# A change to a kernel

A Trainium2 kernel in Tile for eight cores. Each change is traced through the code before it is run; then its result is given, and at the end why.

## The inputs

From the reference program:

~~~python
kernel_name = 'mk_seq_postln_d1_jaxref_r8_59decb'
_drawn_inputs = setup_float32
def setup_float32(seed: int=0):
    np.random.seed(seed)
    _w = jnp.asarray
    def _L0_attn_setup():
        import jax, jax.numpy as jnp
        import numpy as np
        B, T, D = (2, 256, 512)
        H, KVH = (32, 8)
        HD = D // H
        key = jax.random.key(0)
        ks = jax.random.split(key, 5)
        s = 0.02
        return {'x': jax.random.normal(ks[0], (B, T, D), dtype=jnp.float32), 'Wq': jax.random.normal(ks[1], (D, D), dtype=jnp.float32) * s, 'bq': jnp.zeros((D,), dtype=jnp.float32), 'Wk': jax.random.normal(ks[2], (D, KVH * HD), dtype=jnp.float32) * s, 'bk': jnp.zeros((KVH * HD,), dtype=jnp.float32), 'Wv': jax.random.normal(ks[3], (D, KVH * HD), dtype=jnp.float32) * s, 'bv': jnp.zeros((KVH * HD,), dtype=jnp.float32), 'Wo': jax.random.normal(ks[4], (D, D), dtype=jnp.float32) * s, 'bo': jnp.zeros((D,), dtype=jnp.float32)}
    _L0_attn_in = _L0_attn_setup()
    def _L0_ffn_setup():
        import jax, jax.numpy as jnp
        import numpy as np
        HIDDEN = 512
        INTER = 1376
        def _ternary_quantize(w):
            scale = jnp.mean(jnp.abs(w))
            return jnp.clip(jnp.round(w / scale), -1.0, 1.0) * scale
        key = jax.random.key(0)
        kx, kg, ku, kd = jax.random.split(key, 4)
        x = jax.random.normal(kx, (2, 256, HIDDEN), dtype=jnp.float32)
        w_gate = _ternary_quantize(jax.random.normal(kg, (INTER, HIDDEN), dtype=jnp.float32) * 0.02)
        w_up = _ternary_quantize(jax.random.normal(ku, (INTER, HIDDEN), dtype=jnp.float32) * 0.02)
        w_down = _ternary_quantize(jax.random.normal(kd, (HIDDEN, INTER), dtype=jnp.float32) * 0.02)
        return {'x': x, 'w_gate': w_gate, 'w_up': w_up, 'w_down': w_down}
    _L0_ffn_in = _L0_ffn_setup()
    _d = {'L0_attn_x': _L0_attn_in['x'], 'L0_attn_Wq': _L0_attn_in['Wq'], 'L0_attn_bq': _L0_attn_in['bq'], 'L0_attn_Wk': _L0_attn_in['Wk'], 'L0_attn_bk': _L0_attn_in['bk'], 'L0_attn_Wv': _L0_attn_in['Wv'], 'L0_attn_bv': _L0_attn_in['bv'], 'L0_attn_Wo': _L0_attn_in['Wo'], 'L0_attn_bo': _L0_attn_in['bo'], 'L0_ffn_w_gate': _L0_ffn_in['w_gate'], 'L0_ffn_w_up': _L0_ffn_in['w_up'], 'L0_ffn_w_down': _L0_ffn_in['w_down']}
    _x0 = _d['L0_attn_x']
    _d['L0_attn_x'] = jax.random.normal(jax.random.fold_in(jax.random.key(0), 1), (4, 256, 512), dtype=_x0.dtype)
    del _x0
    return _d
def setup_float32(seed=0):
    import zlib
    import numpy as np
    out = dict(_drawn_inputs(seed))
    spreads = {'L0_attn_bq': (0.0, 0.8),
     'L0_attn_bk': (0.0, 0.8),
     'L0_attn_bv': (0.0, 0.1),
     'L0_attn_bo': (0.0, 0.1)}
    factors = {'L0_attn_Wq': 8.0, 'L0_attn_Wk': 8.0}
    for name, (base, spread) in spreads.items():
        noise = np.random.default_rng([zlib.crc32(name.encode()), seed]).standard_normal(out[name].shape)
        drawn = base * np.exp(spread * noise) if base else spread * noise
        out[name] = jnp.asarray(drawn.astype(out[name].dtype))
    for name, factor in factors.items():
        out[name] = (out[name] * factor).astype(out[name].dtype)
    return out
def setup_inputs():
    return {k: jnp.asarray(v).astype(jnp.bfloat16) for k, v in setup_float32(0).items()}
~~~

## The kernel

This version passes the check below.

~~~python
from concourse import mybir
import concourse.bass as bass
from concourse.replica_groups import PhysicalAddress, get_dma_mask_from_physical, logical_to_physical_core_id
A = mybir.ActivationFunctionType
ALU = mybir.AluOpType
AX = mybir.AxisListType
BF = mybir.dt.bfloat16
F32 = mybir.dt.float32
I8 = mybir.dt.int8
I16 = mybir.dt.int16
NEG = -1.0e30
EPS = 1e-5
C = 0.5 - 2.0 ** -16
ALL = ("core_a", "core_b", "hbm")
def input_shard_spec():
    return {
        "L0_attn_x": (("core_a", "core_b"), None, None),
        "L0_ffn_w_gate": (ALL, None),
        "L0_ffn_w_up": (ALL, None),
        "L0_ffn_w_down": (ALL, None),
    }
def route(arm, rank):
    chip = arm.logical - arm.logical % 8
    phys = logical_to_physical_core_id(chip + rank, arm.node_id_4)
    return PhysicalAddress.from_phys(phys), get_dma_mask_from_physical(arm.pa.phys, phys)
class InOrder:
    def __init__(self, tc, eng):
        self.tc, self.eng = tc, eng
    def __getattr__(self, name):
        fn = getattr(self.eng, name)
        def call(*args, **kw):
            return self.tc.keep_in_program_order(fn(*args, **kw))
        return call
def kernel(tc, ins, outs):
    nc = tc.nc
    x = ins["L0_attn_x"]
    out = outs[0]
    sp, pe, act, dve, pool = (InOrder(tc, e) for e in (nc.sync, nc.tensor, nc.scalar, nc.vector, nc.gpsimd))
    with tc.sbuf_pool(name="sb", bufs=1) as sb, tc.psum_pool(name="ps", bufs=1) as ps:
        def psa(name, dt=F32, shape=(128, 512)):
            return ps.tile(list(shape), dt, name=name, tag="a", bufs=3)
        def psb(name, dt=F32, shape=(128, 512)):
            return ps.tile(list(shape), dt, name=name, tag="b", bufs=1)
        def psd(name, dt=F32, shape=(128, 2, 512)):
            return ps.tile(list(shape), dt, name=name, tag="d", bufs=1)
        def psc(name, dt=F32, shape=(128, 512)):
            return ps.tile(list(shape), dt, name=name, tag="c", bufs=2)
        zz = sb.tile([128, 128], BF, name="zz")
        dve.memset(zz[:], 0.0)
        brow = sb.tile([128, 1024], BF, name="brow")
        dve.tensor_copy(out=brow[:].rearrange("p (a c) -> p a c", c=128),
                        in_=zz[:].unsqueeze(1).broadcast_to([128, 8, 128]))
        wide = sb.tile([128, 384], BF, name="wide")
        dve.memset(wide[:], 0.0)
        ident = wide[:, 128:256]
        ones = sb.tile([128, 256], BF, name="ones")
        dve.memset(ones[:], 1.0)
        mske = sb.tile([128, 2], F32, name="mske")
        dve.memset(mske[:, 0:1], 0.0)
        dve.memset(mske[:, 1:2], 0.25)
        for T in range(4):
            dve.memset(mske[32 * T:32 * T + 16, 0:1], 0.25)
            dve.memset(mske[32 * T:32 * T + 16, 1:2], 0.0)
        epsc = sb.tile([128, 1], F32, name="epsc")
        dve.memset(epsc[:], EPS)
        pid_dv = nc.vector.partition_id()
        pid_pe = nc.tensor.partition_id()
        ppe = nc.tensor.snap(pid_pe % 2)
        xt = sb.tile([128, 2, 512], BF, name="xt")
        xv = x[0].rearrange("(t p) d -> t p d", p=128)
        sp.dma_start(out=xt[:, 0], in_=xv[0])
        act.dma_start(out=xt[:, 1], in_=xv[1])
        warm = sb.tile([128, 1], F32, name="warm")
        act.activation(out=warm[:], in_=zz[:, 0:1], func=A.Exp)
        wk = sb.tile([128, 4, 128], BF, name="wk")
        sp.dma_start(out=wk[:], in_=ins["L0_attn_Wk"].rearrange("(p k) c -> p k c", k=4))
        wq = sb.tile([128, 2, 2, 512], BF, name="wq")
        wqv = ins["L0_attn_Wq"].rearrange("(p h k) c -> h p k c", h=2, k=2)
        sp.dma_start(out=wq[:, 0], in_=wqv[0])
        sp.dma_start(out=wq[:, 1], in_=wqv[1])
        wv = sb.tile([128, 4, 128], BF, name="wv")
        sp.dma_start(out=wv[:], in_=ins["L0_attn_Wv"].rearrange("(p k) c -> p k c", k=4))
        def bias(name, lo, n, eng=sp):
            eng.dma_start(out=brow[0:1, lo:lo + n], in_=ins[name].rearrange("(o c) -> o c", o=1))
        bias("L0_attn_bk", 256, 128, act)
        act.dma_start(out=brow[0:2, 0:256].rearrange("e (g d) -> e g d", g=16),
                      in_=ins["L0_attn_bq"].rearrange("(g e d) -> e g d", g=16, e=2))
        wgn = sb.tile([128, 2, 512], BF, name="wgn")
        wun = sb.tile([128, 2, 512], BF, name="wun")
        for wn, key in ((wgn, "L0_ffn_w_gate"), (wun, "L0_ffn_w_up")):
            sp.dma_start(out=wn[0:86], in_=ins[key].rearrange("(s p) h -> p s h", s=2))
        bias("L0_attn_bv", 384, 128)
        bias("L0_attn_bo", 512, 512)
        wdn = sb.tile([128, 768], BF, name="wdn")
        sp.dma_start(out=wdn[0:64, :], in_=ins["L0_ffn_w_down"][:, 0:768])
        sp.dma_start(out=wdn[64:128, 0:736], in_=ins["L0_ffn_w_down"][:, 640:1376])
        wo = sb.tile([128, 4, 512], BF, name="wo")
        for j in range(4):
            sp.dma_start(out=wo[:, j, :], in_=ins["L0_attn_Wo"].rearrange("(g j d) c -> j g d c", g=8, j=4)[j])
        pool.affine_select(out=ident, in_=zz[:], compare_op=ALU.not_equal, fill=1.0,
                           base=0, pattern=[[-1, 128]], channel_multiplier=1)
        pair = sb.tile([128, 2, 128], BF, name="pair")
        pool.affine_select(out=pair[:], in_=zz[:].unsqueeze(1).broadcast_to([128, 2, 128]),
                           compare_op=ALU.not_equal, fill=1.0,
                           base=0, pattern=[[-1, 2], [0, 128]], channel_multiplier=1)
        ipat = sb.tile([128, 2, 4, 32], BF, name="ipat")
        pool.affine_select(out=ipat[:], in_=zz[:].rearrange("p (j r) -> p j r", j=4).unsqueeze(1)
                           .broadcast_to([128, 2, 4, 32]), compare_op=ALU.not_equal, fill=1.0,
                           base=-64, pattern=[[-32, 2], [0, 4], [-1, 32]], channel_multiplier=1)
        strips = sb.tile([64, 2, 128], BF, name="strips")
        pool.affine_select(out=strips[:], in_=zz[0:64].unsqueeze(1).broadcast_to([64, 2, 128]),
                           compare_op=ALU.is_ge, fill=NEG,
                           base=0, pattern=[[1, 2], [-1, 128]], channel_multiplier=2)
        sel = sb.tile([64, 2, 128], BF, name="sel")
        pool.affine_select(out=sel[:], in_=zz[0:64].unsqueeze(1).broadcast_to([64, 2, 128]),
                           compare_op=ALU.not_equal, fill=-1.0,
                           base=-32, pattern=[[-1, 2], [0, 128]], channel_multiplier=1)
        ST = sb.tile([128, 3, 3, 2, 128], BF, name="ST")
        MV = sb.tile([128, 4, 4, 128], BF, name="MV")
        MP = sb.tile([128, 2, 4, 128], BF, name="MP")
        dve.tensor_copy(out=MV[:].rearrange("p t (c b) q -> p (t c) (b q)", c=2),
                        in_=ipat[:].rearrange("p b j r -> p (b j r)").unsqueeze(1).broadcast_to([128, 8, 256]))
        pool.memset(ST[64:128, 0, 2], 0.0)
        pool.memset(MP[:, 0], 0.0)
        def strips_to(T):
            dve.tensor_copy(out=ST[64:128, T, 0:2].rearrange("p b c k -> p (b c) k"),
                            in_=strips[:, bass.ds(pid_dv % 2, 1), :].broadcast_to([64, 4, 128]))
        def sel_to(eng, T):
            eng.tensor_copy(out=ST[0:64, T].rearrange("p b c k -> p b (c k)"),
                            in_=sel[:].rearrange("p c k -> p (c k)").unsqueeze(1).broadcast_to([64, 3, 256]))
        strips_to(0)
        sel_to(dve, 0)
        vaug = sb.tile([128, 2, 8, 17], BF, name="vaug")
        dve.memset(vaug[:, :, :, 16:17], 1.0)
        gT = sb.tile([128, 4, 8, 172], BF, name="gT")
        uT = sb.tile([128, 4, 8, 172], BF, name="uT")
        dT = sb.tile([128, 8, 11, 64], BF, name="dT")
        every = sb.tile([128, 8, 512], BF, name="every")
        mg = sb.tile([128, 4, 172], BF, name="mg")
        mu = sb.tile([128, 4, 172], BF, name="mu")
        md = sb.tile([128, 11, 64], BF, name="md")
        dve.memset(md[96:128, 10, :], 0.0)
        def dummy(tile, n):
            for _ in range(n):
                pe.matmul(tile[:], lhsT=zz[:], rhs=zz[:].unsqueeze(1).broadcast_to([128, 4, 128]), start=True, stop=True)
        with tc.collective(replica_groups=[list(range(8))], sems=10,
                           shared_outs=[gT[:], uT[:], dT[:], every[:]]) as cc:
            wm = psb("wm")
            dummy(wm, 3)
            pxs = [psc("px", BF, (128, 4, 128)) for _ in range(2)]
            for t in range(2):
                for k in range(4):
                    pe.transpose(pxs[t][:, k, :], xt[:, t, :].rearrange("p (c k) -> p k c", k=4)[:, k, :], ident)
            dummy(wm, 1)
            xT = sb.tile([128, 4, 256], BF, name="xT")
            act.copy(out=xT[:, :, 0:128], in_=pxs[0][:])
            dve.tensor_copy(out=xT[:, :, 128:256], in_=pxs[1][:])
            pqs = [psa("pq", F32, (128, 2, 128)) for _ in range(2)]
            pk = psa("pk", F32, (128, 2, 128))
            for t in range(2):
                for k in range(4):
                    pe.matmul(pk[:, t], lhsT=wk[:, k, :], rhs=xT[:, k, 128 * t:128 * t + 128],
                              start=(t == 0 and k == 0), stop=False)
            pe.matmul(pk[:].rearrange("p t k -> p (t k)"), lhsT=brow[:, 256:384], rhs=ones[:], start=False, stop=True)
            wqr = sb.tile([128, 4, 4, 8, 16], BF, name="wqr")
            def reorder(eng, k):
                eng.tensor_copy(out=wqr[:, k], in_=wq[:, k // 2, k % 2, :].rearrange("p (g j d) -> p j g d", g=8, j=4))
            reorder(dve, 0)
            reorder(dve, 1)
            bqr = sb.tile([128, 2, 8, 16], BF, name="bqr")
            dve.tensor_copy(out=bqr[:], in_=brow[:, 0:256].rearrange("p (g i d) -> p i g d", g=8, i=2))
            reorder(dve, 2)
            reorder(dve, 3)
            for slot in (1, 2):
                pool.tensor_copy(out=ST[:, slot], in_=ST[:, 0])
            pool.memset(MP[:, 1], 0.0)
            keo = sb.tile([128, 3, 2, 128], BF, name="keo")
            ksb = sb.tile([128, 2, 128], BF, name="ksb")
            act.copy(out=ksb[:], in_=pk[:])
            for a in range(2):
                m = mske[0:32, a:a + 1]
                dve.tensor_scalar(out=ST[0:32, 0, 0, a], in0=ksb[0:32, 0], scalar1=m, scalar2=None, op0=ALU.mult)
                act.activation(out=ST[0:32, 0, 1, a], in_=ksb[0:32, 1], func=A.Copy, scale=m)
            dve.tensor_copy(out=ST[0:32, 0, 2], in_=ST[0:32, 0, 0])
            for a in range(2):
                m = mske[:, a:a + 1]
                pool.tensor_scalar(out=keo[:, 0:2, a], in0=ksb[:], scalar1=m, scalar2=0.0, op0=ALU.mult, op1=ALU.add)
            pool.tensor_copy(out=keo[:, 2], in_=keo[:, 0])
            def st_k(eng, T):
                eng.tensor_copy(out=ST[0:32, T % 3].rearrange("p t a k -> p (t a k)"),
                                in_=keo[32 * T:32 * T + 32].rearrange("p t a k -> p (t a k)"))
            def q_part(k):
                for j in range(4):
                    pe.matmul(pqs[j // 2][:, j % 2, :], lhsT=wqr[:, k, j].rearrange("p g d -> p (g d)"),
                              rhs=xT[:, k, bass.ds(ppe, 128, step=2)], start=False, stop=(k == 3 and j % 2 == 1))
            for i, pq in enumerate(pqs):
                pe.matmul(pq[:], lhsT=bqr[:, i].rearrange("p g d -> p (g d)"), rhs=pair[:], start=True, stop=False)
            q_part(0)
            q_part(1)
            q_part(2)
            q_part(3)
            qsb = sb.tile([128, 4, 4, 32], BF, name="qsb")
            qo = qsb[:].rearrange("p b j r -> p j b r")
            m0 = MV[0:32, 0].rearrange("p b (j r) -> p j b r", j=4)
            dve.tensor_copy(out=m0[:, 0:2], in_=pqs[0][0:32].rearrange("p j (b r) -> p j b r", b=4))
            act.copy(out=m0[:, 2:4], in_=pqs[1][0:32].rearrange("p j (b r) -> p j b r", b=4))
            dve.tensor_copy(out=qo[:, 0:2], in_=pqs[0][:].rearrange("p j (b r) -> p j b r", b=4))
            act.copy(out=qo[:, 2:4], in_=pqs[1][:].rearrange("p j (b r) -> p j b r", b=4))
            def mv_q(eng, T):
                eng.tensor_copy(out=MV[0:32, T], in_=qsb[32 * T:32 * T + 32].rearrange("p b j r -> p b (j r)"))
            st_k(pool, 1)
            mv_q(pool, 1)
            st_k(pool, 2)
            mv_q(pool, 2)
            def vals(t):
                pv = psc("pv", F32, (128, 128))
                for k in range(4):
                    pe.matmul(pv[:], lhsT=xT[:, k, 128 * t:128 * t + 128], rhs=wv[:, k, :], start=(k == 0), stop=False)
                pe.matmul(pv[:], lhsT=ones[:, 0:128], rhs=brow[:, 384:512], start=False, stop=True)
                return pv
            def vals_copy(t, pv):
                act.copy(out=vaug[:, t, :, 0:16], in_=pv[:].rearrange("p (g d) -> p g d", g=8))
            incs = []
            def ffn_shard(wn, tile):
                for k in range(4):
                    for s in range(2):
                        pe.transpose(tile[:, k, 86 * s:86 * s + 86], wn[0:86, s, 128 * k:128 * k + 128],
                                     ident[0:86, 0:86])
            def ffn_send(mine, dst, sem, tile):
                act.copy(out=mine[:], in_=tile[:])
                incs.append(cc.remote_dma_broadcast_einops(dst[:], mine[:], remote_sem=cc.sems[sem],
                                                           repeat="R p k f -> S p k R f"))
            def down_shard():
                pwd = psd("pwd", BF, (128, 6, 2, 64))
                for c in range(6):
                    n = 128 if c < 5 else 96
                    pe.transpose(pwd[0:n, c].rearrange("p a h -> p (a h)"), wdn[:, 128 * c:128 * c + n], ident)
                return pwd
            def down_send(pwd):
                dve.tensor_scalar(out=md[:, 0:10, :].rearrange("p (a c) h -> p c a h", a=2), in0=pwd[:, 0:5],
                                  scalar1=128.0, scalar2=None, op0=ALU.mult)
                dve.tensor_scalar(out=md[0:96, 10, :], in0=pwd[0:96, 5, 1], scalar1=128.0, scalar2=None, op0=ALU.mult)
                incs.append(cc.remote_dma_broadcast_einops(dT[:].rearrange("p r a h -> p r (a h)"),
                                                           md[:].rearrange("p a h -> p (a h)"),
                                                           remote_sem=cc.sems[2], repeat="R p f -> S p R f"))
            on = sb.tile([128, 4, 8, 16], BF, name="on")
            live = {}
            srcs = {}
            def scores(T, b):
                S, M = ST[:, T % 3], MV[:, T]
                w = 64 if b % 2 == 0 else 128
                if b == 0:
                    srcs[T] = [psa("s01")]
                s = srcs[T][0] if b < 2 else psa("s")
                if b < 2:
                    sv = s[:, 128 * b:128 * b + 2 * w].rearrange("p (a k) -> p a k", a=2)
                    pe.matmul(sv, lhsT=M[:, b, :], rhs=S[:, 0, :, 0:w], start=True, stop=True)
                else:
                    sv = s[:, 0:256 + 2 * w].rearrange("p (a k) -> p a k", a=2)
                    pe.matmul(sv[:, :, 0:128], lhsT=M[:, b, :], rhs=S[:, 2], start=True, stop=True)
                    pe.matmul(sv[:, :, 128:128 + w], lhsT=M[:, b, :], rhs=S[:, 1, :, 0:w], start=True, stop=True)
                srcs[T].append(sv)
            def reduce_max(T, b):
                dve.tensor_reduce(out=MP[:, T % 2, b, 32:34], in_=srcs[T][1 + b], axis=AX.X, op=ALU.max)
            def maxrows(T, half):
                if half == 0:
                    live[T, "pm"] = psc("pm", BF, (128, 4, 128))
                pm = live[T, "pm"][:, 2 * half:2 * half + 2]
                for b in range(2):
                    pe.transpose(pm[:, b, :], MP[:, T % 2, 2 * half + b, :], ident)
                (dve.tensor_copy if T == 3 and half else act.copy)(
                    out=MV[32:34, T, 2 * half:2 * half + 2], in_=pm[32:34])
            def scores_t(T, var, par_out):
                lo = 0 if var == 0 else 2
                for par in range(2):
                    pe.matmul(par_out[:, par], lhsT=ST[:, T % 3, var, par, :], rhs=MV[:, T, lo:lo + 2, :],
                              start=True, stop=True)
            def upper(T):
                st = psb("st", F32, (128, 2, 2, 128))
                scores_t(T, 0, st)
                pt = sb.tile([128, 2, 2, 128], BF, name="pt", bufs=3)
                act.activation(out=pt[:], in_=st[:], func=A.Exp)
                live[T, 0] = pt
            def lower(T):
                st = psd("st2", F32, (128, 2, 2, 2, 128))
                scores_t(T, 2, st[:, 0])
                scores_t(T, 1, st[:, 1])
                live[T, "st"] = st
            def lower_exp(T):
                pt = sb.tile([128, 2, 2, 2, 128], BF, name="pt2", bufs=3)
                act.activation(out=pt[:].rearrange("p v a b q -> p (v a b q)"),
                               in_=live[T, "st"][:].rearrange("p v a b q -> p (v a b q)"), func=A.Exp)
                live[T, 2], live[T, 1] = pt[:, 0], pt[:, 1]
            def last_lower(T):
                for var in (2, 1):
                    st = psa("st3", F32, (128, 2, 2, 128))
                    scores_t(T, var, st)
                    pt = sb.tile([128, 2, 2, 128], BF, name="pt", bufs=3)
                    act.activation(out=pt[:], in_=st[:], func=A.Exp)
                    live[T, var] = pt
            def values(T):
                p0, p2, p1 = (live[T, var] for var in (0, 2, 1))
                o = psc("o", F32, (128, 4, 2, 17))
                for b in range(4):
                    for par in range(2):
                        g = 2 * T + par
                        pe.matmul(o[:, b, par, :], lhsT=(p0, p2)[b // 2][:, par, b % 2, :], rhs=vaug[:, 0, g, :],
                                  start=True, stop=(b < 2))
                        if b >= 2:
                            pe.matmul(o[:, b, par, :], lhsT=p1[:, par, b - 2, :], rhs=vaug[:, 1, g, :],
                                      start=False, stop=True)
                live[T, "o"] = o
            def reciprocal(T):
                rec = sb.tile([128, 4, 2, 1], F32, name="rec", bufs=2)
                dve.reciprocal(out=rec[:], in_=live[T, "o"][:, :, :, 16:17])
                live[T, "rec"] = rec
            def normalize(T):
                dve.tensor_tensor(out=on[:, :, 2 * T:2 * T + 2, :], in0=live[T, "o"][:, :, :, 0:16],
                                  in1=live[T, "rec"][:].broadcast_to([128, 4, 2, 16]), op=ALU.mult)
            pwg = psb("pwg", BF, (128, 4, 172))
            pwu = psd("pwu", BF, (128, 4, 172))
            ffn_shard(wgn, pwg)
            ffn_shard(wun, pwu)
            ffn_send(mg, gT, 0, pwg)
            ffn_send(mu, uT, 1, pwu)
            for b in range(4):
                scores(0, b)
            for b in range(2):
                reduce_max(0, b)
            for b in range(2):
                reduce_max(0, 2 + b)
            pv0 = vals(0)
            maxrows(0, 0)
            vals_copy(0, pv0)
            upper(0)
            scores(1, 0)
            scores(1, 1)
            for b in range(2):
                reduce_max(1, b)
            pv1 = vals(1)
            maxrows(0, 1)
            vals_copy(1, pv1)
            scores(1, 2)
            scores(1, 3)
            for T in range(4):
                if T < 3:
                    for b in range(2):
                        reduce_max(T + 1, 2 + b)
                if T < 3:
                    maxrows(T + 1, 0)
                    lower(T)
                    lower_exp(T)
                else:
                    last_lower(T)
                if T:
                    values(T - 1)
                    if T == 3:
                        down_send(down_shard())
                    reciprocal(T - 1)
                if T < 2:
                    scores(T + 2, 0)
                    scores(T + 2, 1)
                    reduce_max(T + 2, 0)
                if T:
                    normalize(T - 1)
                if T < 2:
                    reduce_max(T + 2, 1)
                if T < 3:
                    maxrows(T + 1, 1)
                    upper(T + 1)
                if T < 2:
                    scores(T + 2, 2)
                    scores(T + 2, 3)
                if T == 0:
                    st_k(pool, 3)
                    mv_q(pool, 3)
            values(3)
            reciprocal(3)
            normalize(3)
            wm3 = psa("wm3")
            pys = [psa("py", F32, (128, 256)) for _ in range(2)]
            for h in range(2):
                cs = slice(256 * h, 256 * h + 256)
                pe.matmul(pys[h][:], lhsT=ones[:, 0:128], rhs=brow[:, 512 + 256 * h:768 + 256 * h], start=True, stop=False)
                for t in range(2):
                    pe.matmul(pys[h][:], lhsT=wide[:, bass.ds(ppe + 128 * (1 - t), 128, step=2)], rhs=xt[:, t, cs],
                              start=False, stop=False)
            act.activation(out=warm[:], in_=epsc[:], func=A.Sqrt)
            oT = sb.tile([128, 4, 4, 32], BF, name="oT")
            for hb in range(2):
                pot = psc("pot", BF, (128, 2, 4, 32))
                for b in (2 * hb, 2 * hb + 1):
                    pe.transpose(pot[:, b % 2].rearrange("p j r -> p (j r)"),
                                 on[:, b].rearrange("p g d -> p (g d)"), ident)
                (dve.tensor_copy if hb == 0 else act.copy)(out=oT[:, :, 2 * hb:2 * hb + 2, :],
                                                           in_=pot[:].rearrange("p b j r -> p j b r"))
            dummy(wm3, 1)
            for h in range(2):
                for j in range(4):
                    pe.matmul(pys[h][:], lhsT=oT[:, j].rearrange("p b r -> p (b r)"),
                              rhs=wo[:, j, 256 * h:256 * h + 256], start=False, stop=(j == 3))
            dummy(wm3, 7)
            def layernorm(srcs, dst, nm, order=None):
                stt = sb.tile([128, 2, 6], F32, name=nm + "s")
                for h in (order or (0, 1)):
                    dve.bn_stats(out=stt[:, h, :], in_=srcs[h])
                mv = sb.tile([128, 2], F32, name=nm + "m")
                dve.bn_aggr(out=mv[:], in_=stt[:])
                sd = sb.tile([128, 1], F32, name=nm + "d")
                act.activation(out=sd[:], in_=mv[:, 1:2], func=A.Sqrt, bias=epsc[:])
                cen = sb.tile([128, 256], F32, name=nm + "c")
                dve.tensor_scalar(out=cen[:], in0=srcs[1], scalar1=mv[:, 0:1], scalar2=None, op0=ALU.subtract)
                rs = sb.tile([128, 1], F32, name=nm + "r")
                dve.reciprocal(out=rs[:], in_=sd[:])
                act.activation(out=dst[:, 256:512], in_=cen[:], func=A.Copy, scale=rs[:])
                dve.tensor_scalar(out=dst[:, 0:256], in0=srcs[0], scalar1=mv[:, 0:1], scalar2=rs[:],
                                  op0=ALU.subtract, op1=ALU.mult)
            x1 = sb.tile([128, 512], BF, name="x1")
            layernorm([pys[0][:], pys[1][:]], x1, "l1")
            x1T = sb.tile([128, 4, 128], BF, name="x1T")
            for h in range(2):
                px1 = psc("px1", BF, (128, 2, 128))
                for k in range(2):
                    pe.transpose(px1[:, k, :], x1[:, 256 * h + 128 * k:256 * h + 128 * k + 128], ident)
                dve.tensor_copy(out=x1T[:, 2 * h:2 * h + 2], in_=px1[:])
            act.activation(out=warm[:], in_=zz[:, 0:1], func=A.Silu)
            for s, dst in ((0, gT), (1, uT), (2, dT)):
                cc.wait_inc(cc.sems[s], incs[s], acquire=[dst[:]])
            gv = gT[:].rearrange("p k r f -> p k (r f)")
            uv = uT[:].rearrange("p k r f -> p k (r f)")
            iq = sb.tile([128, 11, 128], BF, name="iq")
            pds = []
            groups = [(0, 4), (4, 4), (8, 2), (10, 1)]
            st8 = {}
            def gate_up(gi):
                g0, n = groups[gi]
                if gi == 2:
                    pg = psd("pg", F32, (128, 2, 4, 128))[:, 0, 0:n]
                else:
                    pg = (psb if gi == 0 else psa)("pg", F32, (128, n, 128))
                pu = (psb if gi == 2 else psa)("pu", F32, (128, n, 128))
                m = 128 if g0 < 10 else 96
                for pw, wv_ in ((pg, gv), (pu, uv)):
                    for q in range(n):
                        a = g0 + q
                        for k in range(4):
                            pe.matmul(pw[0:m, q, :], lhsT=wv_[:, k, 128 * a:128 * a + m], rhs=x1T[:, k, :],
                                      start=(k == 0), stop=(k == 3))
                st8[gi] = pg, pu
            def silu(gi):
                g0, n = groups[gi]
                m = 128 if g0 < 10 else 96
                pg, pu = st8[gi]
                sg = sb.tile([128, n, 128], F32, name="sg", tag="sg", bufs=3)
                act.activation(out=sg[0:m], in_=pg[0:m], func=A.Silu, scale=1.0 / 128.0)
                st8[gi] = sg, pu
            def inter(gi):
                g0, n = groups[gi]
                m = 128 if g0 < 10 else 96
                sg, pu = st8[gi]
                v = sb.tile([128, n, 128], F32, name="v", tag="v", bufs=3)
                dve.tensor_tensor(out=v[0:m], in0=sg[0:m], in1=pu[0:m], op=ALU.mult)
                st8[gi] = v
            def sign(gi):
                g0, n = groups[gi]
                m = 128 if g0 < 10 else 96
                v = st8[gi]
                s = sb.tile([128, n, 128], F32, name="s", tag="s", bufs=3)
                act.activation(out=s[0:m], in_=v[0:m], func=A.Sign)
                st8[gi] = v, s
            def quant(gi):
                g0, n = groups[gi]
                m = 128 if g0 < 10 else 96
                v, s = st8[gi]
                w = sb.tile([128, n, 128], I16, name="w", tag="w", bufs=2)
                dve.scalar_tensor_tensor(out=w[0:m], in0=s[0:m], scalar=-C, in1=v[0:m], op0=ALU.mult, op1=ALU.add)
                return w
            def clip(gi, w):
                g0, n = groups[gi]
                m = 128 if g0 < 10 else 96
                dve.tensor_scalar(out=iq[0:m, g0:g0 + n], in0=w[0:m], scalar1=127.0, scalar2=-128.0,
                                  op0=ALU.min, op1=ALU.max)
            def down(gi, halves):
                g0, n = groups[gi]
                for h in halves:
                    for a in range(g0, g0 + n):
                        m = 128 if a < 10 else 96
                        pe.matmul(pds[h][:], lhsT=iq[0:m, a, :], rhs=dT[0:m, 4 * h:4 * h + 4, a, :],
                                  start=(a == 0), stop=(a == 10))
            for gi in range(4):
                gate_up(gi)
            pds.extend(psc("pd", F32, (128, 256)) for _ in range(2))
            silu(0)
            inter(0)
            sign(0)
            silu(1)
            w0 = quant(0)
            inter(1)
            clip(0, w0)
            silu(2)
            inter(2)
            sign(1)
            clip(1, quant(1))
            sign(2)
            silu(3)
            inter(3)
            clip(2, quant(2))
            sign(3)
            clip(3, quant(3))
            down(0, (0, 1))
            down(1, (0, 1))
            for h in range(2):
                down(2, (h,))
                down(3, (h,))
            signs, y2s, cs = [], [], []
            for h in range(2):
                s = sb.tile([128, 256], F32, name=f"ds{h}")
                act.activation(out=s[:], in_=pds[h][:], func=A.Sign)
                signs.append(s)
            for h in range(2):
                w = sb.tile([128, 256], I8, name=f"dw{h}")
                dve.scalar_tensor_tensor(out=w[:], in0=signs[h][:], scalar=-C, in1=pds[h][:], op0=ALU.mult, op1=ALU.add)
                y2 = sb.tile([128, 256], F32, name=f"y2{h}")
                (pool, dve)[h].tensor_tensor(out=y2[:], in0=w[:], in1=x1[:, 256 * h:256 * h + 256], op=ALU.add)
                y2s.append(y2[:])
            act.activation(out=warm[:], in_=epsc[:], func=A.Sqrt)
            mine = sb.tile([128, 512], BF, name="mine")
            layernorm(y2s, mine, "l2")
            for arm in tc.SwitchCoreId([mybir.EngineType.Pool, mybir.EngineType.SP, mybir.EngineType.Activation], n=256):
                rank = arm.logical % 8
                if rank:
                    pa, mask = route(arm, 0)
                    cc.remote_dma(every[:, rank, :], mine[:], remote_sem=cc.sems[2 + rank],
                                  pid=pa.pnc, routing_id=pa.rid, dma_engine_mask=mask)
                else:
                    rows = out.rearrange("b (i s) d -> b s i d", s=2)
                    nc.sync.dma_start(out=rows[0, 0], in_=mine[:])
                    for q, r in enumerate((1, 2, 4, 5, 6, 3, 7)):
                        pr, _ = route(arm, r)
                        inc = get_dma_mask_from_physical(pr.phys, arm.pa.phys).bit_count()
                        cc.wait_inc(cc.sems[2 + r], inc, acquire=[every[:, r, :]])
                        (nc.sync, nc.scalar)[q % 2].dma_start(out=rows[r // 2, r % 2], in_=every[:, r, :])
~~~

## The check

Each version is built for the chip and then run in the instruction-level simulator with its race detector on. The run must end, and the outputs must be finite and agree with the reference within bounds. A version can fail by a data race, a semaphore race, a deadlock, NaN or inf, wrong values, a read of memory that it has not written, or a refusal by the build. The simulator fills memory that was never written with NaN and refuses most reads of bytes that still belong to an earlier tile. Tile gives a tile its slot at its first write; tiles of one tag take their slots in the order in which the code first writes them, while other ready work may be reordered; a deadlock over slots is found when the kernel is built.

## Change 1, to the kernel above

~~~diff
--- before.py
+++ after.py
@@ -97,6 +97,7 @@
         wo = sb.tile([128, 4, 512], BF, name="wo")
         for j in range(4):
             sp.dma_start(out=wo[:, j, :], in_=ins["L0_attn_Wo"].rearrange("(g j d) c -> j g d c", g=8, j=4)[j])
+        wo3 = sb.tile([128, 512], BF, name="wo3")
         pool.affine_select(out=ident, in_=zz[:], compare_op=ALU.not_equal, fill=1.0,
                            base=0, pattern=[[-1, 128]], channel_multiplier=1)
         pair = sb.tile([128, 2, 128], BF, name="pair")
@@ -231,19 +232,21 @@
                 incs.append(cc.remote_dma_broadcast_einops(dst[:], mine[:], remote_sem=cc.sems[sem],
                                                            repeat="R p k f -> S p k R f"))
             def down_shard():
-                pwd = psd("pwd", BF, (128, 6, 2, 64))
+                pwd = psa("pwd", BF, (128, 6, 2, 64))
                 for c in range(6):
                     n = 128 if c < 5 else 96
                     pe.transpose(pwd[0:n, c].rearrange("p a h -> p (a h)"), wdn[:, 128 * c:128 * c + n], ident)
                 return pwd
             def down_send(pwd):
-                dve.tensor_scalar(out=md[:, 0:10, :].rearrange("p (a c) h -> p c a h", a=2), in0=pwd[:, 0:5],
-                                  scalar1=128.0, scalar2=None, op0=ALU.mult)
-                dve.tensor_scalar(out=md[0:96, 10, :], in0=pwd[0:96, 5, 1], scalar1=128.0, scalar2=None, op0=ALU.mult)
+                act.activation(out=md[:, 0:10, :].rearrange("p (a c) h -> p c a h", a=2), in_=pwd[:, 0:5],
+                               func=A.Copy, scale=128.0)
+                act.activation(out=md[0:96, 10, :], in_=pwd[0:96, 5, 1], func=A.Copy, scale=128.0)
                 incs.append(cc.remote_dma_broadcast_einops(dT[:].rearrange("p r a h -> p r (a h)"),
                                                            md[:].rearrange("p a h -> p (a h)"),
                                                            remote_sem=cc.sems[2], repeat="R p f -> S p R f"))
             on = sb.tile([128, 4, 8, 16], BF, name="on")
+            on3 = sb.tile([128, 4, 2, 16], BF, name="on3")
+            pool.memset(on[:, :, 6:8, :], 0.0)
             live = {}
             srcs = {}
             def scores(T, b):
@@ -291,13 +294,12 @@
                 act.activation(out=pt[:].rearrange("p v a b q -> p (v a b q)"),
                                in_=live[T, "st"][:].rearrange("p v a b q -> p (v a b q)"), func=A.Exp)
                 live[T, 2], live[T, 1] = pt[:, 0], pt[:, 1]
-            def last_lower(T):
-                for var in (2, 1):
-                    st = psa("st3", F32, (128, 2, 2, 128))
-                    scores_t(T, var, st)
-                    pt = sb.tile([128, 2, 2, 128], BF, name="pt", bufs=3)
-                    act.activation(out=pt[:], in_=st[:], func=A.Exp)
-                    live[T, var] = pt
+            def last_lower(var):
+                st = psa("st3", F32, (128, 2, 2, 128))
+                scores_t(3, var, st)
+                pt = sb.tile([128, 2, 2, 128], BF, name="pt", bufs=3)
+                act.activation(out=pt[:], in_=st[:], func=A.Exp)
+                live[3, var] = pt
             def values(T):
                 p0, p2, p1 = (live[T, var] for var in (0, 2, 1))
                 o = psc("o", F32, (128, 4, 2, 17))
@@ -315,7 +317,7 @@
                 dve.reciprocal(out=rec[:], in_=live[T, "o"][:, :, :, 16:17])
                 live[T, "rec"] = rec
             def normalize(T):
-                dve.tensor_tensor(out=on[:, :, 2 * T:2 * T + 2, :], in0=live[T, "o"][:, :, :, 0:16],
+                dve.tensor_tensor(out=on[:, :, 2 * T:2 * T + 2, :] if T < 3 else on3[:], in0=live[T, "o"][:, :, :, 0:16],
                                   in1=live[T, "rec"][:].broadcast_to([128, 4, 2, 16]), op=ALU.mult)
             pwg = psb("pwg", BF, (128, 4, 172))
             pwu = psd("pwu", BF, (128, 4, 172))
@@ -350,18 +352,20 @@
                     maxrows(T + 1, 0)
                     lower(T)
                     lower_exp(T)
+                    if T:
+                        values(T - 1)
+                        reciprocal(T - 1)
                 else:
-                    last_lower(T)
-                if T:
-                    values(T - 1)
-                    if T == 3:
-                        down_send(down_shard())
-                    reciprocal(T - 1)
+                    last_lower(2)
+                    values(2)
+                    last_lower(1)
+                    reciprocal(2)
+                    normalize(2)
                 if T < 2:
                     scores(T + 2, 0)
                     scores(T + 2, 1)
                     reduce_max(T + 2, 0)
-                if T:
+                if 0 < T < 3:
                     normalize(T - 1)
                 if T < 2:
                     reduce_max(T + 2, 1)
@@ -374,36 +378,54 @@
                 if T == 0:
                     st_k(pool, 3)
                     mv_q(pool, 3)
+                if T == 1:
+                    for j in range(4):
+                        pool.tensor_copy(out=wo3[32 * j:32 * j + 32, :], in_=wo[96:128, j, :])
+                if T == 2:
+                    pwd = down_shard()
+            down_send(pwd)
+            act.activation(out=warm[:], in_=epsc[:], func=A.Sqrt)
+            pys = [get("py", F32, (128, 256))[:] for get in (psb, psd)]
+            def residual(h):
+                pe.matmul(pys[h], lhsT=ones[:, 0:128], rhs=brow[:, 512 + 256 * h:768 + 256 * h], start=True, stop=False)
+                for t in range(2):
+                    pe.matmul(pys[h], lhsT=wide[:, bass.ds(ppe + 128 * (1 - t), 128, step=2)],
+                              rhs=xt[:, t, 256 * h:256 * h + 256], start=False, stop=False)
+            oT = sb.tile([128, 4, 4, 32], BF, name="oT")
+            oT3 = sb.tile([128, 4, 32], BF, name="oT3")
+            def project(h):
+                for j in range(4):
+                    pe.matmul(pys[h], lhsT=oT[:, j].rearrange("p b r -> p (b r)"),
+                              rhs=wo[:, j, 256 * h:256 * h + 256], start=False, stop=False)
+            residual(0)
+            pot = psc("pot", BF, (128, 4, 4, 32))
+            for b in range(4):
+                pe.transpose(pot[:, b].rearrange("p j r -> p (j r)"), on[:, b].rearrange("p g d -> p (g d)"), ident)
+            dve.tensor_copy(out=oT[:], in_=pot[:].rearrange("p b j r -> p j b r"))
             values(3)
             reciprocal(3)
             normalize(3)
+            residual(1)
+            project(0)
+            pot3 = psc("pot3", F32, (128, 4, 32))
+            for b in range(4):
+                for j in range(4):
+                    pe.matmul(pot3[32 * j:32 * j + 32, b, :], lhsT=on3[:, b].rearrange("p e d -> p (e d)"),
+                              rhs=ident[:, 32 * j:32 * j + 32], start=True, stop=True)
+            dve.tensor_copy(out=oT3[:], in_=pot3[:])
+            project(1)
             wm3 = psa("wm3")
-            pys = [psa("py", F32, (128, 256)) for _ in range(2)]
+            st1 = sb.tile([128, 2, 6], F32, name="l1s")
             for h in range(2):
-                cs = slice(256 * h, 256 * h + 256)
-                pe.matmul(pys[h][:], lhsT=ones[:, 0:128], rhs=brow[:, 512 + 256 * h:768 + 256 * h], start=True, stop=False)
-                for t in range(2):
-                    pe.matmul(pys[h][:], lhsT=wide[:, bass.ds(ppe + 128 * (1 - t), 128, step=2)], rhs=xt[:, t, cs],
-                              start=False, stop=False)
-            act.activation(out=warm[:], in_=epsc[:], func=A.Sqrt)
-            oT = sb.tile([128, 4, 4, 32], BF, name="oT")
-            for hb in range(2):
-                pot = psc("pot", BF, (128, 2, 4, 32))
-                for b in (2 * hb, 2 * hb + 1):
-                    pe.transpose(pot[:, b % 2].rearrange("p j r -> p (j r)"),
-                                 on[:, b].rearrange("p g d -> p (g d)"), ident)
-                (dve.tensor_copy if hb == 0 else act.copy)(out=oT[:, :, 2 * hb:2 * hb + 2, :],
-                                                           in_=pot[:].rearrange("p b j r -> p j b r"))
-            dummy(wm3, 1)
-            for h in range(2):
-                for j in range(4):
-                    pe.matmul(pys[h][:], lhsT=oT[:, j].rearrange("p b r -> p (b r)"),
-                              rhs=wo[:, j, 256 * h:256 * h + 256], start=False, stop=(j == 3))
+                pe.matmul(pys[h], lhsT=oT3[:].rearrange("p b r -> p (b r)"), rhs=wo3[:, 256 * h:256 * h + 256],
+                          start=False, stop=True)
+                dve.bn_stats(out=st1[:, h, :], in_=pys[h])
             dummy(wm3, 7)
-            def layernorm(srcs, dst, nm, order=None):
-                stt = sb.tile([128, 2, 6], F32, name=nm + "s")
-                for h in (order or (0, 1)):
-                    dve.bn_stats(out=stt[:, h, :], in_=srcs[h])
+            def layernorm(srcs, dst, nm, stt=None):
+                if stt is None:
+                    stt = sb.tile([128, 2, 6], F32, name=nm + "s")
+                    for h in range(2):
+                        dve.bn_stats(out=stt[:, h, :], in_=srcs[h])
                 mv = sb.tile([128, 2], F32, name=nm + "m")
                 dve.bn_aggr(out=mv[:], in_=stt[:])
                 sd = sb.tile([128, 1], F32, name=nm + "d")
@@ -416,7 +438,7 @@
                 dve.tensor_scalar(out=dst[:, 0:256], in0=srcs[0], scalar1=mv[:, 0:1], scalar2=rs[:],
                                   op0=ALU.subtract, op1=ALU.mult)
             x1 = sb.tile([128, 512], BF, name="x1")
-            layernorm([pys[0][:], pys[1][:]], x1, "l1")
+            layernorm(pys, x1, "l1", st1)
             x1T = sb.tile([128, 4, 128], BF, name="x1T")
             for h in range(2):
                 px1 = psc("px1", BF, (128, 2, 128))
~~~

### Trace

1. The hunks, in order.
- `wo3`: new SBUF tile [128, 512] BF, bufs=1.
- `down_shard`: `pwd` moves from PSUM tag d to tag a. `down_send`: two scaled copies move from the Vector engine to the Scalar engine. New `on3` [128,4,2,16]; a Pool memset covers `on[:, :, 6:8, :]`.
- `last_lower` takes one `var`, with T fixed at 3.
- `normalize(3)` writes `on3` instead of `on`.
- Loop: `values`/`reciprocal` move into the T<3 branch; T=3 interleaves `last_lower` with `values(2)`; Pool fills `wo3` at T=1; `down_shard` runs at T=2.
- Tail: `pys` moves from tag a to tags b and d; `pot` becomes one tile; `oT3`, `pot3`, `residual`, `project` are new; four-column-tile matmuls appear; bn_stats moves ahead of `layernorm`.
- `layernorm` takes an optional `stt`.

2. Shapes and PSUM space. The bank budget is a:3, b:1, d:2 (st2 is 1024 fp32 = 4 KiB), c:2, which makes 8. `pwd` is 768 x 2 = 1536 B and fits one tag-a bank. `pot` is 512 x 2 = 1024 B, `pot3` 512 B, `py` 1024 B. No slot grows. SBUF grows by 1024 + 256 + 256 B per partition, which is small.

3. Tag a order. At T=1 the last score tiles are `scores(3, 2)` and `scores(3, 3)`; T=2 reads them first with `reduce_max(3, 2)` and `reduce_max(3, 3)`. Next come `pwd` (end of T=2), `st3` (var 2), `st3` (var 1), then `wm3`. Does `pwd`, read only after the loop, block something it waits on? The two `st3` tiles take the other two slots, so all three slots are in use without a wait on `pwd`. `wm3` needs one slot back; `down_send(pwd)` and both exps are earlier on the Scalar queue and depend only on earlier PE work. There is no cycle.

4. Tags b and d. Tag b: st(3) from `upper(3)`, then `py`, then `pg` of group 0, then `pu` of group 2. `residual(0)` waits for the exp in `upper(3)`, which is earlier. Tag d: st2(2), `py`, `pg` of group 2; `lower_exp(2)` frees the first. `pg` of group 0 waits for the last `layernorm` read of `pys[0]`, and `pg` of group 2 for that of `pys[1]`. Those reads precede `x1`, which precedes every `gate_up` matmul. Tag a at `gate_up` is pu0, pg1, pu1, then pg3 and pu3 waiting for `inter(0)` and `silu(1)`; neither needs later PE work. `gate_up(2)`'s `pu` waits for `silu(0)`, which needs only `gate_up(0)`.

5. Tag c, two slots. T=2 holds pm3 and o1; `maxrows(3, 1)` and `normalize(1)` free both. T=3 takes o2, then `pot`. o3 needs the slot of o2, freed by `normalize(2)`. `pot3` needs the slot of `pot`, freed by `dve.tensor_copy(out=oT[:], ...)`. Vector order is reciprocal(2), normalize(2), copy to oT, reciprocal(3), normalize(3), copy to oT3. PE order is values(2), scores for var 1, residual(0), pot transposes, values(3), residual(1), project(0), pot3 matmuls, project(1). Each Vector item waits only on PE items before those that wait on it. No cycle here.

6. The `pt` tiles, bufs=3. First writes: upper(0), upper(1), upper(2), upper(3), var 2, var 1. upper(3) replaces upper(0), read by values(0) at T=1. Var 2 replaces upper(1), read by values(1) at T=2. Var 1 replaces upper(2), read by `values(2)`, which now precedes `last_lower(1)` in the code. `values(3)` then finds upper(3), var 2 and var 1 all live. `pt2` at T=2 is st2(2)'s, read by values(2).

7. `pwd` operands. c=0..4 write 128 partitions, c=5 writes 96, from `wdn` columns 640:736. Rows 0:64 hold 0:768 and rows 64:128 hold 0:736, so all read bytes are loaded. The activation reads `pwd[:, 0:5]` as [128,5,2,64] into md viewed as c, a, h = 5,2,64: equal shapes, three free dims. The second reads `pwd[0:96, 5, 1]`. By the Trainium skill's PSUM page, the Scalar engine may read any dtype there at element alignment; the destination is SBUF. Transposed runs of 128 or 128-wide bf16 columns are even and word-aligned. Multiplying by 128 is exact in bf16. `md[96:128, 10]` still comes from the early memset.

8. Send bookkeeping. `incs` is still appended gate, up, down, so `incs[2]` pairs with `cc.sems[2]`. `down_send` precedes the `wait_inc` loop. `md` has one slot and is not rewritten after the send.

9. Who writes `on`? The columns for g=0..5 come from normalize(0..2), and g=6,7 from the Pool memset. The transposes read `on[:, b]` in full, all written. Thus partitions 96..127 of `oT` are zero, and `project` adds nothing from heads of T=3, although it still multiplies `wo[96:128]`, which is loaded and finite.

10. `wo3` layout. `wo` partition is 16g+d with j in the free dim. `wo3[32 * j:32 * j + 32, :]` from `wo[96:128, j, :]` gives row 32j+16(g-6)+d equal to Wo for (g, j, d). All four j cover 128 rows. Both operands are SBUF, 32 partitions starting at 0, 32, 64 or 96. The copies are on Pool at T=1, long after the wo DMAs are traced; Tile carries the waits to PE.

11. `pot3` arithmetic. A matmul gives lhsT.T @ rhs: lhsT `on3[:, b]` is [128, 32], rhs `ident[:, 32j:32j+32]` is [128, 32]. Result element (m, n) is on3[32j+n, b, m], written at partition 32j+m. The partition of `on` is (j r), so this is row (e d) at offset 32j, column r. Then `oT3[32j+16e+d, b, r]` meets `wo3` row 32j+16e+d: the sum over partitions runs over j, e, d, with g=6+e. Output rows are (b r), as in `project`. The result equals the omitted part.

12. Is an output at partitions 32, 64, 96 legal and safe? The TensorE page of the Trainium skill states column tiles 0/32/64/96, taken from the output's start partition, and has M=32 tiling measured. K=128 starts at row 0, so all four are one row tile, and between matmuls only different row tiles of one tiling mode sharing a bank and quadrant collide. Whether the builder infers the column tile without an argument is not printed; the operand positions fit the rule.

13. `start=True` for each pot3 matmul. The PSUM page of the Trainium skill says it clears bits in the bank for the written quadrant only, leaving data. Four b per quadrant use columns 32b..32b+31, none accumulates later, so earlier columns survive. All 128 x 128 values are written before the copy.

14. `pys` groups. pys[0]: start in residual(0), two residual matmuls, four from project(0), one with `stop=True`. pys[1]: the same. No other start touches those banks meanwhile: `pot`, o3, `pot3` are in tag c, `wm3` in a. Each group has 1+2+4+1 matmuls, against 1+2+4 formerly plus the split part. bn_stats on pys[0] follows its stop through a dependency and may overlap PE on pys[1], another bank. Closed.

15. Python details. `pys` holds APs; `layernorm(pys, x1, "l1", st1)` indexes them. The l2 call leaves `stt` None and allocates. `order` is no longer used anywhere. `pwd` is bound at T=2 before `down_send(pwd)`. `cs` is reassigned later to a list.

16. Weighing. No data race, unwritten read or slot cycle was found, and the split projection sums the same terms. The riskiest new access is `pot3[32 * j:32 * j + 32, b, :]`, closed by the column-tile rule with j=0..3 and `start=True, stop=True`. The remaining doubt is a builder restriction on start partition 96. The forecast is a pass.

Verdict before the run: it passes the check (chance of passing: 83 in 100).

### Result

The version passed the check.

## Why change 1 passed

A near version read memory that it had not written, or went out of bounds:

~~~text
concourse.bass_interp.WorkerFailure: Worker process crashed during simulation: 1 (exit code 1), 2 (exit code 1), 3 (exit code 1), 4 (exit code 1), 5 (exit code 1), 6 (exit code 1), 7 (exit code 1), 8 (exit code 1)
Worker 1 raised ValueError: wo3_153: access pattern [[16384, 4], [1, 8192]] at element offset 0, with 2-byte elements, spans bytes [0, 16384) of each partition, counted from the tensor's first byte there, but the tensor's bytes there are [0, 1024). On trn2 a run past the end does not wrap into the next partition: it lands on whatever is allocated after the tensor in the same one. Keep the access inside the tensor, or allocate one tensor that covers the whole range
[cut]
~~~

From that version to this one:

~~~diff
--- before.py
+++ after.py
@@ -99,7 +99,4 @@
             sp.dma_start(out=wo[:, j, :], in_=ins["L0_attn_Wo"].rearrange("(g j d) c -> j g d c", g=8, j=4)[j])
         wo3 = sb.tile([128, 512], BF, name="wo3")
-        for e in range(2):
-            sp.dma_start(out=wo3[:].rearrange("(j e d) c -> e j d c", j=4, e=2)[e],
-                         in_=ins["L0_attn_Wo"].rearrange("(g j d) c -> g j d c", g=8, j=4)[6 + e])
         pool.affine_select(out=ident, in_=zz[:], compare_op=ALU.not_equal, fill=1.0,
                            base=0, pattern=[[-1, 128]], channel_multiplier=1)
@@ -382,10 +379,12 @@
                     st_k(pool, 3)
                     mv_q(pool, 3)
+                if T == 1:
+                    for j in range(4):
+                        pool.tensor_copy(out=wo3[32 * j:32 * j + 32, :], in_=wo[96:128, j, :])
                 if T == 2:
                     pwd = down_shard()
             down_send(pwd)
             act.activation(out=warm[:], in_=epsc[:], func=A.Sqrt)
-            py = psd("py", F32, (128, 2, 512))
-            pys = [py[:, h, 0:256] for h in range(2)]
+            pys = [get("py", F32, (128, 256))[:] for get in (psb, psd)]
             def residual(h):
                 pe.matmul(pys[h], lhsT=ones[:, 0:128], rhs=brow[:, 512 + 256 * h:768 + 256 * h], start=True, stop=False)
~~~

The place most likely to break is filling `wo3`, because its row order (j, e, d) differs from the order of `wo`, where a partition is 16g+d and j is in the free dimension. The kernel uses `pool.tensor_copy(out=wo3[32 * j:32 * j + 32, :], in_=wo[96:128, j, :])`. Each copy names 32 consecutive partitions through dim 0, so row 32j+16e+d receives Wo for (6+e, j, d). That is the row `oT3` meets after the four `pot3` matmuls per b.

The near version viewed the destination as `wo3[:].rearrange("(j e d) c -> e j d c", j=4, e=2)[e]`. Its non-leading dimension walks partitions. The message shows j's step, 32 rows of 512 elements, as `[16384, 4]`, and d and c merged into `[1, 8192]`: 16384 bytes in a partition where the tensor has 1024.

The message states the deciding rule, and the Trainium skill's DMA and SBUF pages agree: the partition comes from dim 0 alone, and later steps run along the same partition. The near version also held both halves of `py` in one tag-d tile; its run stopped at `wo3`, so that difference is not run there.

The trace in hindsight. The forecast was right. Steps 10 and 11 decided it: they match the rows of `wo3` to `oT3`. Step 10 checks start partitions and extents, but never names the dim-0 rule.

Step 15 is false in "`cs` is reassigned later to a list": the change removes `cs = slice(256 * h, 256 * h + 256)`, so `signs, y2s, cs = [], [], []` is the only binding of `cs` left. Nothing breaks by it, since `residual` writes its slices out.

Recounted and holding: `pwd` 1536 B, 8 matmuls per `pys` group, 1024 + 256 + 256 B of growth.

The pass settles, for the simulator and build, step 12's doubt about outputs at partitions 32, 64 and 96; on a chip this is not run. Step 12 left the builder's column-tile inference open.

To carry over. When a change regroups weight rows across partitions, check that every SBUF operand reaches its partitions through dim 0 alone, one contiguous block per compute instruction, and recompute the row order against the other matmul operand.
